# Regular path: how the exponentiated attention weights reach the Vector engine's message products, with the semaphore counts between ScalarE and VectorE

A Trainium2 kernel in raw Bass, reviewed for correctness before it was run.

## The reference

~~~python
import numpy as np
import jax
import jax.numpy as jnp
def _softmax(x, axis=-1):
    return jax.nn.softmax(x, axis=axis)
def _gelu(x):
    return jax.nn.gelu(x, approximate=True)
def _silu(x):
    return jax.nn.silu(x)
def _sigmoid(x):
    return jax.nn.sigmoid(x)
def _layernorm(x, axis=-1, eps=1e-05):
    m = jnp.mean(x, axis=axis, keepdims=True)
    v = jnp.var(x, axis=axis, keepdims=True)
    return (x - m) / jnp.sqrt(v + eps)
def _scatter_add(tgt, idx, src, axis=0):
    return tgt.at[idx].add(src)
def _segment_sum(src, seg, n):
    return jax.ops.segment_sum(src, seg, n)
kernel_name = 'mk_gnn_resnorm_d2_gnn_r16_fe69d6'
def setup_inputs(seed: int=0):
    np.random.seed(seed)
    _w = jnp.asarray
    def _rec_inputs():
        import jax
        import jax.numpy as jnp
        _gk = jax.random.key(seed)
        x = -0.0004402 + 1 * jax.random.normal(jax.random.fold_in(_gk, 1), (6250, 16), jnp.float32)
        src = jax.random.randint(jax.random.fold_in(_gk, 2), (200000,), 0, 6250, jnp.int32)
        dst = jax.random.randint(jax.random.fold_in(_gk, 3), (200000,), 0, 6250, jnp.int32)
        _o = jnp.argsort(dst, stable=True)
        src = src[_o]
        dst = dst[_o]
        edge_attr_16 = -3.57403e-05 + 0.999761 * jax.random.normal(jax.random.fold_in(_gk, 12), (200000, 16), jnp.float32)
        return (x, src, dst, edge_attr_16)
    x, src, dst, edge_attr_16 = _rec_inputs()
    def _L0_gnn_setup():
        import jax, jax.numpy as jnp
        import numpy as np
        N_NODES = 1875
        N_EDGES = 18750
        IN_FEATS = 16
        OUT_FEATS = 16
        EDGE_DIM = 16
        key = jax.random.key(seed)
        ks = jax.random.split(key, 8)
        feat = jax.random.normal(ks[0], (N_NODES, IN_FEATS), dtype=jnp.float32)
        efeat = jax.random.normal(ks[1], (N_EDGES, EDGE_DIM), dtype=jnp.float32)
        W_msg = jax.random.normal(ks[2], (EDGE_DIM, IN_FEATS * OUT_FEATS), dtype=jnp.float32) * 0.1
        b_msg = jnp.zeros((IN_FEATS * OUT_FEATS,), dtype=jnp.float32)
        W_attn = jax.random.normal(ks[3], (EDGE_DIM, IN_FEATS * OUT_FEATS), dtype=jnp.float32) * 0.1
        b_attn = jnp.zeros((IN_FEATS * OUT_FEATS,), dtype=jnp.float32)
        src = jax.random.randint(ks[4], (N_EDGES,), 0, N_NODES, dtype=jnp.int32)
        dst = jax.random.randint(ks[5], (N_EDGES,), 0, N_NODES, dtype=jnp.int32)
        return {'feat': feat, 'efeat': efeat, 'W_msg': W_msg, 'b_msg': b_msg, 'W_attn': W_attn, 'b_attn': b_attn, 'src': src, 'dst': dst}
    _L0_gnn_all = _L0_gnn_setup()
    _L0_gnn_in = {k: v for k, v in _L0_gnn_all.items() if k in ('W_msg', 'b_msg', 'W_attn', 'b_attn')}
    del _L0_gnn_all
    def _L1_gnn_setup():
        import jax, jax.numpy as jnp
        import numpy as np
        N_NODES = 6250
        N_EDGES = 200000
        D_FEAT = 16
        key = jax.random.key(seed)
        k1, k2, k3 = jax.random.split(key, 3)
        x = jax.random.normal(k1, (N_NODES, D_FEAT), dtype=jnp.float32)
        edge_index = jax.random.randint(k2, (2, N_EDGES), 0, N_NODES, dtype=jnp.int64)
        edge_attr = jax.random.normal(k3, (N_EDGES, D_FEAT), dtype=jnp.float32)
        return {'x': x, 'edge_index': edge_index, 'edge_attr': edge_attr}
    _L1_gnn_all = _L1_gnn_setup()
    _L1_gnn_in = {k: v for k, v in _L1_gnn_all.items() if k in ()}
    del _L1_gnn_all
    return {'x': x, 'src': src, 'dst': dst, 'edge_attr_16': edge_attr_16, 'L0_gnn_W_msg': _L0_gnn_in['W_msg'], 'L0_gnn_b_msg': _L0_gnn_in['b_msg'], 'L0_gnn_W_attn': _L0_gnn_in['W_attn'], 'L0_gnn_b_attn': _L0_gnn_in['b_attn']}
def reference(x, src, dst, edge_attr_16, L0_gnn_W_msg, L0_gnn_b_msg, L0_gnn_W_attn, L0_gnn_b_attn):
    import jax
    import jax.numpy as jnp
    def _L0_gnn_ref(feat, efeat, W_msg, b_msg, W_attn, b_attn, src, dst):
        import jax, jax.numpy as jnp
        import numpy as np
        N_NODES = 1875
        N_EDGES = 18750
        IN_FEATS = 16
        OUT_FEATS = 16
        EDGE_DIM = 16
        N, in_f = feat.shape
        E = efeat.shape[0]
        w_m = (efeat @ W_msg + b_msg).reshape(E, in_f, -1)
        w_a = (efeat @ W_attn + b_attn).reshape(E, in_f, -1)
        h_src = feat[src][:, :, None]
        e1 = w_m * h_src
        e2 = w_a * h_src
        seg_max = jax.ops.segment_max(e2, dst, num_segments=N)
        ex = jnp.exp(e2 - seg_max[dst])
        denom = jax.ops.segment_sum(ex, dst, num_segments=N)
        attn = ex / denom[dst]
        ft = jax.ops.segment_sum(e1 * attn, dst, num_segments=N)
        return ft.sum(axis=1)
    def _L1_gnn_ref(x, edge_index, edge_attr):
        import jax, jax.numpy as jnp
        import numpy as np
        N_NODES = 6250
        N_EDGES = 200000
        D_FEAT = 16
        nb_node = x.shape[0]
        dst = edge_index[1]
        sums = jax.ops.segment_sum(edge_attr, dst, num_segments=nb_node)
        counts = jax.ops.segment_sum(jnp.ones((edge_attr.shape[0],), dtype=edge_attr.dtype), dst, num_segments=nb_node)
        denom = jnp.where(counts > 0, counts, jnp.ones_like(counts))
        return sums / denom[:, None]
    edge_index = jnp.stack([src, dst])
    x = _layernorm(x + _L0_gnn_ref(x, edge_attr_16, L0_gnn_W_msg, L0_gnn_b_msg, L0_gnn_W_attn, L0_gnn_b_attn, src, dst), axis=-1)
    x = _layernorm(x + _L1_gnn_ref(x, edge_index, edge_attr_16), axis=-1)
    return x
_drawn_inputs = setup_inputs
def setup_inputs(seed=0):
    import zlib
    import numpy as np
    out = dict(_drawn_inputs(seed))
    spreads = {'L0_gnn_b_msg': (0.0, 0.1), 'L0_gnn_b_attn': (0.0, 0.1)}
    factors = {}
    for name, (base, spread) in spreads.items():
        noise = np.random.default_rng([zlib.crc32(name.encode()), seed]).standard_normal(out[name].shape)
        drawn = base * np.exp(spread * noise) if base else spread * noise
        out[name] = jnp.asarray(drawn.astype(out[name].dtype))
    for name, factor in factors.items():
        out[name] = (out[name] * factor).astype(out[name].dtype)
    return out
~~~

## The kernel before

This version passed the check below.

Parts that the change does not touch are left out, as marked.

~~~python
import concourse.bass as bass
from concourse import mybir
from contextlib import ExitStack
import math
N = 6250
E = 200000
L = 8
NC = 49
NP = 128 * NC
EB = 512
NB = 391
EC = 1563
EP = 128 * EC
CH = 32
NQ = 49
NT = 239
NS = NT
ARENA = 47824
RC = 240
NR = 128 * RC
RW = 64
DW = 640
MW = 640
ZROW = NR + RC
K = 100
BIG = -1.0e35
NONE = 100000.0
PADS = -1.0e25
LOW = -3.0e38
WIDE = 880.0
NQE = 4
# ... lines 32 to 40 left out
FULL = plan(lambda t: min(EC, 64 + 8 * t))
RCAPS = [56, 45, 43, 41, 40, 40, 39, 38, 38, 37, 37, 36, 36, 35, 35, 35, 34, 34, 34, 33, 33, 33, 32, 32, 32, 32, 31, 31, 31,
         30, 30, 30, 30, 29, 29, 29, 28, 28, 28, 27, 27, 26, 26, 25, 25, 24, 23, 22]
RANKS = [1, 2, 3, 4, 5, 0] + list(range(6, NC - 1))
CAPS = [38] + [RCAPS[x] for x in RANKS]
CAND = 8
RK1 = NC - 1
MAIN = NC - 13
REST = NC - MAIN
BATCH = [(0, REST - 4), (REST - 4, REST - 2), (REST - 2, REST)]
DEG = [c + c % 2 for c in CAPS]
BINS = 64
LOB, HB = 21, 26
NBT = NB + 5
FAKE = 32 * (NP - N)
HALF = [0] + [12 + math.ceil(5.5 * math.sqrt(32 * c)) for c in range(1, NC + 1)]
WLO = max(h - 32 * c for c, h in enumerate(HALF))
CUTC = [1, CAND + 1, 28, NC + 1]
RUNLO = [WLO + 32 * c - HALF[c] for c in CUTC[0:3]]
RUNHI = [WLO + 32 * (c - 1) + HALF[c - 1] for c in CUTC[1:4]]
PART = [sum(c >= x for x in CUTC[1:3]) for c in range(NC + 1)]
BY_ACT = [c for c in range(1, NC + 1) if c % 5 in (2, 4)]
BY_DVE = [c for c in range(1, NC + 1) if c not in BY_ACT]
def sizes(d):
    return min((s for s in ([8] * e + [6] * f for e in range(9) for f in range(4)) if sum(s) == d), key=len)
GRP, FIRST, LAST = [], [], []
# ... lines 67 to 71 left out
NGR = len(GRP)
PAIR, FROM = [], []
# ... lines 74 to 77 left out
RING = 64
AT, OLD, at, held = [], [], 0, []
for g in range(NGR):
# ... lines 81 to 85 left out
    AT.append(at)
    OLD.append(max(over) if over else None)
    at += n
STEPS, MADE, USED, p, c = [], {}, {}, 0, 0
while c < NGR:
    i = len(STEPS)
    cons = c if MADE.get(LAST[GRP[c][0]], i) < i else None
    spare = cons is not None and p < NGR and i % 12 == 6 and c + 1 < NGR and p > LAST[GRP[c + 1][0]]
    prod = p if not spare and p < NGR and (OLD[p] is None or USED.get(OLD[p], i) <= i - 2) else None
    STEPS.append((prod, cons))
    if prod is not None:
        MADE[p] = i
        p += 1
    if cons is not None:
        USED[c] = i
        c += 1
CUTS = [(0, 16), (16, 32), (32, RK1)]
FR = 80
FAT, FOLD, at, held = [], [], 0, []
for g in range(NGR):
# ... lines 106 to 108 left out
    over = [h for h, lo, m in held if lo < at + n and at < lo + m] + [LAST[k - 4]] * (k >= 4)
    held = [(h, lo, m) for h, lo, m in held if h not in over] + [(g, at, n)]
    FAT.append(at)
    FOLD.append(max(over) if over else None)
    at += n
SEGS = [[g] for g in range(LAST[0] + 1)]
for g in range(LAST[0] + 1, NGR):
    if GRP[g][0] < NC - 1 and g > FIRST[GRP[g][0]] and FAT[g] > FAT[g - 1]:
        SEGS[-1].append(g)
    else:
        SEGS.append([g])
HMS = [x + 1 for x, seg in enumerate(SEGS) for g in seg]
FINS = {USED[LAST[k]]: k for k in range(NC)}
NST = len(STEPS) + 4
NORMS = [p for p, c in STEPS].index(FIRST[MAIN + 4] + 2)
ADDS = [c for p, c in STEPS[-8:] if p is None]
def KEPT(n):
    return (n + 1) // 2
def gnn_kernel(nc, xt, dst, src, ea, eat, es, wc, cst, cst2, out):
    f32, bf16, i32 = mybir.dt.float32, mybir.dt.bfloat16, mybir.dt.int32
    ALU, ACT, AX = mybir.AluOpType, mybir.ActivationFunctionType, mybir.AxisListType
    RECD = nc.dram_tensor("rec_d", [EP, RW], i32, kind="Internal").ap()
    RTD = nc.dram_tensor("rt_d", [NR, 4], f32, kind="Internal").ap()
    NIDD = nc.dram_tensor("nid_d", [NR + 2], f32, kind="Internal").ap()
    E0D = nc.dram_tensor("e0_d", [NR], f32, kind="Internal").ap()
    CND = nc.dram_tensor("cn_d", [NR], f32, kind="Internal").ap()
    MKD = nc.dram_tensor("mk_d", [RC, MW], f32, kind="Internal").ap()
    FLD = nc.dram_tensor("fl_d", [2, RC], f32, kind="Internal").ap()
    FLGD = nc.dram_tensor("flg_d", [RC, L * 128], bf16, kind="Internal").ap()
    YD = nc.dram_tensor("y_d", [NP, 32], f32, kind="Internal").ap()
    DTD = nc.dram_tensor("dt_d", [ZROW + 1, DW], f32, kind="Internal").ap()
    ctx = ExitStack()
    with ctx:
        def sb(name, shape, dt=f32):
            return ctx.enter_context(nc.sbuf_tensor(name, shape, dt))
        def sem(name):
            return ctx.enter_context(nc.semaphore(name))
        AR = sb("AR", [128, ARENA])
        def arena(lowest=0):
            used = [lowest]
            def take(shape, dt=f32):
                size = math.prod(shape[1:])
                words = size // 2 if dt == bf16 else size
                lo = used[0]
                used[0] += words + words % 2
                assert used[0] <= ARENA, used[0]
                x = AR[0:shape[0], lo:lo + words]
                x = x if dt == f32 else x.bitcast(dt)
                dims = "abcd"[:len(shape) - 1]
                if len(shape) > 2:
# ... lines 159 to 163 left out
        CUM = prep([128, HB, RK1])
        KI = prep([128, RK1], i32)
        OHK = prep([128, RK1, NC])
        RH = prep([128, RK1, 2, NC])
        OHQ = prep([128, RK1, 128])
        ONES = prep([128, 128])
        FB = prep([128, NB])
        JK = prep([128, 512])
        WF = prep([17, 512])
        WD = prep([17, 512])
        FLW = prep([1, 512], bf16)
        WH = prep([17, 3, 512], bf16)
        WSQ = prep([17, 512])
        BK = prep([128, EB])
        WRUN = [prep([128, hi - lo]) for lo, hi in zip(RUNLO, RUNHI)]
        FI, FF = WRUN[1][0:1, 0:NB].bitcast(i32), WRUN[2][0:1, 0:NB]
        JK2 = prep([128, 512])
        JKA = prep([128, 2, 512])
        CS2 = prep([128, 352])
        NB05, SCL, OFS, KKC = (CS2[:, 50 * x:50 * x + 50] for x in range(4))
        WWC, PADM, RPOS = CS2[:, 200:250], CS2[:, 250:299], CS2[:, 300:300 + NC]
        RAW = prep([128, 50])
        RAT = prep([128, 50])
        E5 = prep([128, 1])
        RI = prep([128, 3], i32)
        R0 = prep([128, 1], i32)
        SRC0 = prep([128, CAPS[0]], i32)
        KEY, KT, HOT = (prep([128, CAND]) for _ in range(3))
        KM, EC0 = (prep([128, 1]) for _ in range(2))
        RK = prep([128, RK1])
        WV = prep([1, 4])
        QE = EC // NQE + 1
        XLO = 16 * FR + 17 * max(DEG[0::3])
        XL = arena(XLO)([125, 800])
        chk = arena(XLO + 800)
        EAL = chk([128, 2, 16 * QE])
        SQ = chk([128, 2, 16, QE + 1], bf16)
        NRM = sb("NRM", [128, 8])
        WID = sb("WID", [1, 4])
        SELN = sb("SELN", [128, 1])
        SELD = sb("SELD", [128, 1])
        E0I = sb("E0I", [128, NC], i32)
        CS = sb("CS", [128, 884])
        IDN, TRI, E127 = CS[:, 0:128], CS[:, 128:256], CS[:, 256:257]
        NVAL, RID, IO8 = CS[:, 257:307], CS[:, 307:547], CS[:, 547:555]
        SENT, ONE = CS[0:1, 555:557], CS[0:1, 557:685]
        IOTA, CAPB = CS[:, 692:820], CS[:, 820 + LOB:820 + LOB + HB]
        KO = CS[:, 868:868 + CAND]
        IDB = sb("IDB", [128, 128], bf16)
        BC = sb("BC", [128, 50])
        QF = sb("QF", [128, 50])
        QI = sb("QI", [128, 50], i32)
        EM = gen([128, 3, L * 512])
        BF = RH.rearrange("p c v k -> p (c v k)")[:, 0:4096].rearrange("p (b e) -> p b e", b=8)
        CB = sb("CB", [128, 50])
        SS = sb("SS", [128, 50])
        DG = sb("DG", [128, NC])
        T1 = gen([128, NC])
        TI = gen([128, NC], i32)
        TJ = gen([128, NC], i32)
        NRW = gen([128, NC])
        INC = gen([128, NC])
        OFF = gen([128, 1])
        NV = gen([128, NC, 4])
        TOT = sb("TOT", [1, 1], i32)
        SI = gen([128, NC], i32)
        GI = gen([128, NC], i32)
# ... lines 231 to 233 left out
        GJ = gen([128, NC], i32)
        GK = gen([128, NC], i32)
        ZR = gen([128, RC])
        FLGT = EM[0:120, 0, 0:1024].bitcast(bf16).rearrange("p (h j r) -> p h j r", h=2, j=L)
        M1 = EM[:, 2, 0:960]
        RT = EM[:, 2, 960:1920].rearrange("p (c w) -> p c w", w=4)
        F4 = EM[:, 2, 1920:2880].rearrange("p (w c) -> p w c", w=4)
        F5 = EM[:, 2, 2880:3840].rearrange("p (w c) -> p w c", w=4)
        CX = gen([4, 132])
        CT = gen([4, 128])
        CY = gen([128, 4])
# ... lines 245 to 247 left out
        RE = gen([128, RC])
        RCN = gen([128, RC])
        RN = gen([128, RC])
        TN = gen([120, 2, 130])
        TE = gen([120, 2, 128])
        TC = gen([120, 2, 128])
        MKT = gen([120, 2, MW])
        FLT = gen([120, 2, 2])
        FLG2 = gen([128, 2, 2, RC])
        NID = gen([128, RC])
        E0 = gen([128, RC], i32)
        CNT = gen([128, RC])
        INV = EM[:, 0, 2176:4096].rearrange("p (c j) -> p c j", j=L)
        VAL = gen([128, RC, L])
        FLO = gen([128, RC, L])
        DI = gen([128, DW])
        WS = sb("WS", [K, 512], bf16)
        chunks = [(4096 * q, min(CH, EC - CH * q)) for q in range(NQ)]
        SR = gen([128, EC], i32)
        RB = gen([128, 2, CH, RW])
        REC = gen([128, 4, L * RW])
        HM = gen([128, 2, L * 16])
        LT = sb("LT", [K, 3, L * 128], bf16)
        MA = gen([128, 1024])
        MX = gen([128, 256])
        MF = gen([128, 256])
        MT = gen([128, 2, 256])
        MK = gen([128, 3, MW])
        MC = gen([128, RC, 4])
        U = gen([128, 4, 128])
        UA = gen([128, 128])
        DNS = gen([128, 4, DW])
        EV = gen([128, 3, L * 16])
        GC = 7
        NG = NC // GC
        EMF = EM[:, :, :].rearrange("p b e -> p (b e)")
        DTT = EMF[:, 0:2 * GC * DW].rearrange("p (b c w) -> p b c w", b=2, w=DW)
        RR = EMF[:, 2 * GC * DW:2 * GC * DW + 256 * GC]
        FLR = EMF[0:120, 0:4 * DW].rearrange("p (h k w) -> p h k w", h=2, w=DW)
        FXS = EMF[0:120, 4 * DW:6 * DW].rearrange("p (h w) -> p h w", w=DW)
        QW = 2 * RC
        SCR = [EMF[:, 4096 + QW * i:4096 + QW * i + QW] for i in range(16)]
        RSH = gen([128, 2, RC + 1])
        CSH = gen([128, 3, 2, RC + 1])
        RBF = RB[:, :, :, :].rearrange("p b c w -> p (b c w)")
        LN, TP = RBF[:, 0:256 * GC], RBF[:, 256 * GC:512 * GC]
        VALF = VAL[:, :, :].rearrange("p c j -> p (c j)")
        FT, SA = (VALF[:, 16 * NC * k:16 * NC * k + 16 * NC].rearrange("p (c k) -> p c k", k=16) for k in range(2))
        XN = gen([128, NC, 16])
        Y = gen([128, NC, 16])
        Y2 = gen([128, NC, 16])
        ST = gen([128, 4, NC])
        RCN2 = gen([128, NC])
        HGF = reg([128, 16 * FR])
# ... lines 302 to 304 left out
        XE = reg([128, 17 * sum(xtop)], i32)
        RM = reg([128, max(DEG), 16])
        XP = reg([128, roff[1] + max(DEG[1::2]), K], bf16)
        VLD = reg([128, BINS])
        FLR2 = reg([128, 2, BINS])
        MXC = reg([128, 2, 28])
        CM = reg([128, 2, NC])
        RRT = reg([128, 256])
        TPT = reg([128, 256])
        DNR = reg([128, 512])
        FT2 = reg([128, 2, 16])
        OUTR = reg([128, NC, 32])
        RCG = reg([128, NC])
        DEGR = reg([128, NC])
        POS = reg([128, NC])
        NODE = reg([128, NC], i32)
        EMR = reg([128, RING * 512])
        PKI, DGI = (EMR[:, 64 * x:64 * x + NC].bitcast(i32) for x in range(2))
        YN = reg([128, NC, 32])
        spare = XP[:, max(DEG[MAIN - 1:]):roff[1], :].rearrange("p j k -> p (j k)").bitcast(f32)
        XNN = spare[:, 0:16 * NC].rearrange("p (c w) -> p c w", w=16)
        STN = spare[:, 16 * NC:19 * NC].rearrange("p (x c) -> p x c", c=NC)
        STI = spare[:, 16 * NC:19 * NC].bitcast(i32).rearrange("p (x c) -> p x c", c=NC)
        STS = spare[:, 19 * NC:19 * NC + 3 * REST].rearrange("p (x c) -> p x c", c=REST)
        SSI = spare[:, 19 * NC:19 * NC + 3 * REST].bitcast(i32).rearrange("p (x c) -> p x c", c=REST)
        YS = CS[:, 128:128 + 16 * REST].rearrange("p (c w) -> p c w", w=16)
        SQS = YN[:, 0:REST, 0:16]
        YB = YN[:, :, 0:16]
        SUF = sb("SUF", [128, HB])
        CNTB = sb("CNTB", [128, HB])
        LASTP = sb("LASTP", [128, HB + 1])
        VIO = sb("VIO", [128, 1])
        RCL = sb("RCL", [128, REST])
        PW = ctx.enter_context(nc.psum_tensor("PW", [128, 4, 512], f32))
        PTB = ctx.enter_context(nc.psum_tensor("PTB", [128, L * 128], bf16))
        PX = ctx.enter_context(nc.psum_tensor("PX", [128, 3, 512], f32))
        PMB = PX[:, 0, :]
        PWF = PW[:, :, :].rearrange("p b x -> p (b x)")
        OH = PWF[:, 512:512 + HB * RK1].rearrange("p (b c) -> p b c", c=RK1)
        DGC, QFR, KF, PK, FE1 = (PWF[:, 1760 + RK1 * x:1760 + RK1 * x + RK1] for x in range(5))
        BASE = PWF[:, 2000:2000 + HB]
        PDN = PX[:, 1:3, :].rearrange("p b e -> p (b e)")
        PDR = PX[:, 2, :]
        PAIRS = [PW[:, 0:2, :], PW[:, 2:4, :]]
        EXP = PX[:, 0:2, :].rearrange("p b e -> p (b e)")
        names = """d_cs d_f d_w d_w2 d_sr d_i0 d_ini d_sc0 d_rl d_s1 d_tl d_mkd d_out d_xn d_fl d_fg d_lr d_fx
            v_hm v_ev v_x1 v_x3 v_tot v_id v_hist v_perm v_tab v_low v_M v_sa v_ln v_p v_pc v_q v_blk v_q0 v_e0 v_c a_c d_b0 d_wr d_c2 v_srch v_rr v_tr v_rb v_w v_gi
            v_mult v_tree v_rmax v_scan v_gm v_sub v_ex v_fx v_e v_var v_fin
            p_f p_o p_x p_y p_t p_T p_W p_mT p_S p_MB p_sum p_lr p_fx p_hist p_perm p_g
            a_w a_T a_exp a_mc a_dn a_z a_u a_r a_m a_ex a_fx
            g_m g_b d_sc d_x a_sq p_sq p_c p_v v_nrm a_x a_p a_out d_y d_yl d_yz v_xm d_xg v_ys d_ou v_ad""".split()
        S = {n: sem(n) for n in names}
        d_xi = [sem(f"d_xi{i}") for i in range(2)]
# ... lines 358 to 383 left out
        def hg_sem(g):
            k, j0, n, a = GRP[g]
            return d_h0[a] if k == 0 else d_hl[a] if k == NC - 1 else d_h[k % 4]
        def hg_count(g):
            k, j0, n, a = GRP[g]
            if k in (0, NC - 1):
                return 16 * min(n, CAPS[k] - j0)
            return 16 * sum(CAPS[x] for x in range(1, k + 1) if x % 4 == k % 4)
        def em(g, lo=0, hi=None):
            hi = GRP[g][2] if hi is None else hi
            return EMR[:, 512 * (AT[g] + lo):512 * (AT[g] + hi)]
        def feat(g, lo=0, hi=None):
            k, j0, n, a = GRP[g]
            hi = n if hi is None else hi
            return HGF[:, 16 * (FAT[g] + lo):16 * (FAT[g] + hi)]
        def edge(k):
# ... lines 400 to 540 left out
        def _(g):
# ... lines 542 to 567 left out
            def gather(k, h):
                j0, n = GRP[h][1:3]
                for j in range(j0, min(j0 + n, CAPS[k])):
                    at = xoff[k % 3] + 17 * j
                    node = SRC0[:, j:j + 1] if k == 0 else XE[:, at:at + 1]
                    g.indirect_dma_start(feat(h, j - j0, j - j0 + 1), None, xt,
                                         bass.IndirectOffsetOnAxis(ap=node, axis=0)).then_inc(hg_sem(h), 16)
# ... lines 575 to 587 left out
            def regular():
# ... lines 589 to 596 left out
                def feats(k):
                    g.wait_ge(d_xe[k % 3], 16 * (k // 3 + 1))
                    for h in range(FIRST[k] + (k == 1), LAST[k] + 1):
                        if FOLD[h] is not None:
                            g.wait_ge(S["v_mult"], FROM[FOLD[h] + 1])
                        if h == FIRST[k] + 1 and k + 1 < NC:
# ... lines 603 to 648 left out
                for b, (lo, hi) in enumerate(BATCH):
                    if hi < REST:
# ... lines 651 to 654 left out
                        norm(lo, hi)
                    else:
                        g.wait_ge(S["v_ys"], 1)
                    if b == 0:
# ... lines 659 to 744 left out
        def _(a):
            a.wait_ge(S["d_w"], 16)
            a.activation(WH[:, 0, :], WF[:, :], ACT.Copy).then_inc(S["a_w"], 1)
            a.wait_ge(S["v_w"], 1)
            a.activation(WH[:, 1, :], WD[:, :], ACT.Copy).then_inc(S["a_w"], 1)
            a.activation(WSQ[:, :], WF[:, :], ACT.Square).then_inc(S["a_sq"], 1)
            a.wait_ge(S["d_x"], 16)
# ... lines 752 to 776 left out
            def regular():
                def evac(g):
                    n = GRP[g][2]
                    a.wait_ge(S["p_T"], g + 1)
                    if g >= 3:
                        a.wait_ge(S["p_W"], FROM[g - 2])
                    a.activation(LT[:, g % 3, 0:128 * n], PTB[0:K, 0:128 * n], ACT.Copy).then_inc(S["a_T"], 1)
                def sums(k):
                    a.wait_ge(S["p_g"], LAST[k] + 1)
                    if k >= 1:
                        a.wait_ge(S["v_fin"], k)
                    a.activation(DNR, PDR, ACT.Copy).then_inc(S["a_dn"], 1)
                def result(k):
                    a.wait_ge(S["v_fin"], k + 1)
                    a.activation(OUTR[:, k, 0:16], FT2[:, k % 2, :], ACT.Copy, scale=POS[:, k:k + 1]).then_inc(S["a_out"], 1)
                def weights(g):
                    k, j0, n, x = GRP[g]
                    return em(g).rearrange("p (x a o) -> p x a o", a=2, o=16)[:, :, 0, :], 8 * n, CM[:, 1, k:k + 1]
                def half(w):
                    return EXP[:, 0:16 * w].rearrange("p (x o) -> p x o", o=16)
                def first(k):
                    d = DEG[k]
# ... lines 799 to 802 left out
                    h = upper(edge(k))
                    a.activation(part(k, 0, 96).rearrange("p j (x w) -> p j x w", x=2)[:, :, :, 0:16], twice(h), ACT.Copy)\
                     .then_inc(S["a_p"], 1)
                    a.activation(part(k, 80, 96), h, ACT.Copy).then_inc(S["a_p"], 1)
                def second(k):
                    a.wait_ge(S["v_x1"], k + 1)
                    if k >= 2:
                        a.wait_ge(S["p_T"], LAST[k - 2] + 1)
                    a.activation(part(k, 0, 96).rearrange("p j (x w) -> p j x w", x=2)[:, :, :, 16:32], twice(upper(RM[:, 0:DEG[k], :])),
                                 ACT.Copy).then_inc(S["a_p"], 1)
                a.wait_ge(S["g_m"], 6)
                first(0)
                second(0)
                evac(0)
                evac(1)
                for i in range(NST + 1):
                    p, c = STEPS[i] if i < len(STEPS) else (None, None)
                    for k in range(1, NC):
                        if p == FIRST[k] - 4:
                            first(k)
                        if p == FIRST[k] - 3:
                            second(k)
                    if i - 2 in FINS:
                        sums(FINS[i - 2])
                    if c is not None:
                        x, w, shift = weights(c)
                        a.wait_ge(S["v_M"], GRP[c][0] + 1)
                        if c >= 1:
                            a.wait_ge(S["v_gm"], 2 * c)
                        a.activation(half(w), x[:, 0:w, :], ACT.Exp, bias=shift).then_inc(S["a_x"], 1)
                        a.wait_ge(S["a_x"], 2 * c + 1)
                        a.activation(x, x, ACT.Exp, bias=shift).then_inc(S["a_exp"], 1)
                    if c is not None:
                        a.wait_ge(S["a_exp"], c + 1)
                        a.wait_ge(S["v_gm"], 2 * c + 1)
                        a.activation(half(w), x[:, w:2 * w, :], ACT.Copy).then_inc(S["a_x"], 1)
                    if p is not None and p + 2 < NGR:
                        evac(p + 2)
                    if FINS.get(i - 4, NC) < NC - 2:
                        result(FINS[i - 4])
                lo, hi = BATCH[2]
                for x in range(2):
                    a.wait_ge(S["v_var"], x + 1)
                    a.activation(STS[:, 2, lo:hi], STS[:, 1, lo:hi], ACT.Sqrt).then_inc(S["a_z"], 1)
            def general():
                a.wait_ge(S["v_srch"], 1)
                def evac(t):
                    a.wait_ge(S["p_T"], t + 1)
                    if t >= 3:
                        a.wait_ge(S["p_W"], 4 * (t - 3) + 4)
                    a.activation(LT[0:48, t % 3, :], PTB[0:48, :], ACT.Copy).then_inc(S["a_T"], 1)
                def same(t):
                    a.wait_ge(d_mk[t % 3], 16 * (t // 3 + 1))
                    a.activation(UA[:, :], MK[:, t % 3, 0:128], ACT.Abs, bias=NID[:, t:t + 1], scale=-1.0)\
                     .then_inc(S["a_u"], 1)
                    a.wait_ge(S["a_u"], 2 * t + 1)
                    a.activation(U[:, t % 4, :], UA[:, :], ACT.Relu, bias=1.0, scale=-1.0).then_inc(S["a_u"], 1)
                    a.wait_ge(S["a_u"], 2 * t + 2)
                a.wait_ge(S["g_b"], 8)
                def product(t, j):
                    a.wait_ge(S["v_hm"], t + 1)
                    a.wait_ge(S["p_W"], 4 * t + 2)
                    for i in range(16):
                        x = a.activation(EM[:, t % 3, 512 * j + 32 * i:512 * j + 32 * i + 32],
                                         PW[:, j, 32 * i:32 * i + 32], ACT.Copy,
                                         scale=HM[:, t % 2, 16 * j + i:16 * j + i + 1])
                    x.then_inc(S["a_m"], 1)
                def sums(u):
                    a.wait_ge(S["p_sum"], u + 1)
                    if u >= 4:
                        a.wait_ge(d_st[u % 4], 16 * (u // 4))
                    a.activation(DNS[:, u % 4, :], PDN[:, 0:DW], ACT.Copy).then_inc(S["a_dn"], 1)
                def weights(t, nt, pace):
                    if t + 2 < nt:
# ... lines 877 to 884 left out
                    if t < nt:
                        a.wait_ge(S["v_scan"], 2 * t + 2)
                        a.activation(MC[:, t, :].rearrange("p (h k) -> p h k", k=2),
                                     MT[:, t % 2, :].rearrange("p (h r) -> p h r", r=128)[:, :, 0:128:127], ACT.Copy)\
                         .then_inc(S["a_mc"], 1)
                        v = EM[:, t % 3, :].rearrange("p (x a o) -> p x a o", a=2, o=16)[:, :, 0, :]
                        a.wait_ge(S["v_sub"], 2 * t + 2)
                        a.activation(v, v, ACT.Exp).then_inc(S["a_exp"], 1)
                evac(0)
                evac(1)
# ... lines 895 to 901 left out
                a.wait_ge(S["p_fx"], 1)
                a.activation(FXS[:, :, :], PW[0:120, :, :].rearrange("p (h b) w -> p h (b w)", h=2)[:, :, 0:DW], ACT.Copy)\
                 .then_inc(S["a_fx"], 1)
                for g in range(NG):
# ... lines 906 to 920 left out
        def _(pe):
# ... lines 922 to 955 left out
            def regular():
# ... lines 957 to 979 left out
                def gsum(g, lo, hi):
                    k, j0, n, a = GRP[g]
                    half = n // 2
                    if g in ADDS:
                        n = half + KEPT(half)
                    for j in range(lo, min(hi, n)):
                        if j == 0:
                            if a == 0 and k >= 1:
                                pe.wait_ge(S["a_dn"], k)
                            pe.wait_ge(S["a_exp"], g + 1)
                            pe.wait_ge(S["v_gm"], 2 * g + 1)
                        if j == half:
                            if g in ADDS:
                                pe.wait_ge(S["v_ad"], ADDS.index(g) + 1)
                            else:
                                pe.wait_ge(S["v_gm"], 2 * g + 2)
                        x = em(g, j, j + 1).rearrange("p (i a o) -> p a i o", a=2, o=16)
                        i = pe.matmul(PDR, IDN, x, start=(a == 0 and j == 0),
                                      stop=(g == LAST[k] and j == n - 1))
# ... lines 999 to 1004 left out
                for i in range(NST):
                    p, c = STEPS[i] if i < len(STEPS) else (None, None)
                    nx = STEPS[i + 1][0] if i + 1 < len(STEPS) else None
                    old = STEPS[i - 1][1] if 1 <= i <= len(STEPS) else None
                    ahead = [(p, x) for x in range(2, GRP[p][2] // 2)] if p is not None else []
                    ahead += [(nx, 0), (nx, 1)] if nx is not None else []
                    for x in range(4):
                        if x < len(ahead):
                            W(*ahead[x])
                        if old is not None:
                            gsum(old, 2 * x, 2 * x + 2)
                        if x == 1 and p is not None and p + 2 < NGR:
                            T(p + 2)
            def general():
# ... lines 1019 to 1053 left out
                def gsum(t, *slots):
                    for j in slots:
                        if j == 0:
                            if t >= 1:
                                pe.wait_ge(S["a_dn"], t)
                            pe.wait_ge(S["v_gm"], 2 * t + 1)
                            pe.matmul(PDN[:, 512:DW], U[:, t % 4, :], EV[:, t % 3, :], start=True, stop=True)\
                              .then_inc(S["p_S"], 1)
                        if j == 4:
                            pe.wait_ge(S["v_gm"], 2 * t + 2)
                        em = EM[:, t % 3, 512 * j:512 * j + 512].rearrange("p (i a o) -> p a i o", a=2, o=16)
                        i = pe.matmul(PDN[:, 0:512], U[:, t % 4, :], em, start=(j == 0), stop=(j == L - 1))
                        if j == L - 1:
                            i.then_inc(S["p_sum"], 1)
# ... lines 1068 to 1101 left out
                for h in range(2):
                    for c in range(5):
                        for k in range(2):
                            to = PMB[:, RC * (1 - k) + 120 * h:RC * (1 - k) + 120 * h + 120] if c == 4 else \
                                PW[:, c // 2 + 2 * (1 - k), RC * (c % 2) + 120 * h:RC * (c % 2) + 120 * h + 120]
                            i = pe.transpose(to, FLR[:, h, k, 128 * c:128 * c + 128], CS[0:120, 0:120])
                i.then_inc(S["p_lr"], 1)
                pe.wait_ge(S["v_fx"], 1)
                for h in range(2):
                    for c in range(5):
                        of = (SCR[12], SCR[13], SCR[14])[c // 2]
                        at = (RC * (c % 2) if c < 4 else 0) + 120 * h
                        i = pe.transpose(PW[0:120, 2 * h + c // 4, 128 * (c % 4):128 * (c % 4) + 128], of[:, at:at + 120], IDN)
                i.then_inc(S["p_fx"], 1)
            fork(pe, regular, general)
        @block.vector
        def _(v):
            chain = [0]
            lk = ctx.enter_context(nc.semaphore("v_link"))
# ... lines 1121 to 1156 left out
            M = CAND + 1
# ... lines 1158 to 1256 left out
            def regular():
# ... lines 1258 to 1291 left out
                        v.wait_ge(hg_sem(g), hg_count(g))
                    if lo == FIRST[k]:
                        v.wait_ge(S["v_ev"], k + 1)
                    n = sum(GRP[g][2] for g in range(lo, hi))
                    h = feat(lo, 0, n).rearrange("p (j i) -> p j i", i=16)
                    v.tensor_tensor(h, h, FLR2[:, k % 2, j0:j0 + n].unsqueeze(2).broadcast_to([128, n, 16]), ALU.max)\
                     .then_inc(S["v_hm"], 1)
                def mult(s):
                    g, j = PAIR[s]
                    k = GRP[g][0]
                    if j == 0:
                        v.wait_ge(S["v_hm"], HMS[g])
                        if OLD[g] is not None:
                            v.wait_ge(S["p_g"], OLD[g] + 1)
                    v.wait_ge(S["p_W"], s + 1)
                    w = PAIRS[s % 2].rearrange("p j (i c) -> p (j i) c", c=32)
                    hb = feat(g, j, j + 2).unsqueeze(2).broadcast_to([128, 32, 32])
                    x = s - FROM[FIRST[k]]
                    v.tensor_tensor_reduce(em(g, j, j + 2).rearrange("p (x c) -> p x c", c=32), w, hb, 1.0, LOW, ALU.mult, ALU.max,
                                           accum_out=MXC[:, k % 2, x:x + 1]).then_inc(S["v_mult"], 1)
                def collapse(k):
                    n = FROM[LAST[k] + 1] - FROM[FIRST[k]]
                    v.wait_ge(S["v_mult"], FROM[LAST[k] + 1])
                    link(v.tensor_reduce(CM[:, 0, k:k + 1], MXC[:, k % 2, 0:n], AX.X, ALU.max))
                    v.tensor_scalar(CM[:, 1, k:k + 1], CM[:, 0, k:k + 1], -1.0, None, ALU.mult).then_inc(S["v_M"], 1)
                def gm(g, h):
                    w = 8 * GRP[g][2]
                    v.wait_ge(S["a_x"], 2 * g + 1 + h)
                    y = em(g).rearrange("p (x a o) -> p x a o", a=2, o=16)[:, w * h:w * h + w, 1, :]
                    v.tensor_tensor(y, y, EXP[:, 0:16 * w].rearrange("p (x o) -> p x o", o=16), ALU.mult).then_inc(S["v_gm"], 1)
                def pairs(g):
                    half = GRP[g][2] // 2
                    keep = KEPT(half)
                    v.wait_ge(S["a_exp"], g + 1)
                    v.wait_ge(S["v_gm"], 2 * g + 2)
                    sums = em(g, half, 2 * half - keep)
                    v.tensor_tensor(sums, sums, em(g, half + keep, 2 * half), ALU.add).then_inc(S["v_ad"], 1)
                def mean(k):
                    v.wait_ge(S["v_ev"], k + 1)
                    v.tensor_reduce(OUTR[:, k, 16:32], edge(k).rearrange("p j i -> p i j"), AX.X, ALU.add).then_inc(S["v_sa"], 1)
                def weigh(k):
                    v.wait_ge(S["a_dn"], k + 1)
                    if k >= 2:
                        v.wait_ge(S["a_out"], k - 1)
                    d = DNR
                    link(v.reciprocal(RRT, d[:, 0:256]))
                    link(v.tensor_tensor(TPT, d[:, 256:512], RRT, ALU.mult))
                    v.tensor_reduce(FT2[:, k % 2, :], TPT.rearrange("p (i o) -> p o i", o=16), AX.X, ALU.add).then_inc(S["v_fin"], 1)
                def wide(z):
                    return z.unsqueeze(2).broadcast_to([128, z.shape[1], 16])
                def spread(sq, st):
                    link(v.tensor_reduce(st[:, 0, :], sq, AX.X, ALU.add))
                    return v.tensor_scalar(st[:, 1, :], st[:, 0, :], 1.0 / 16, 1.0e-5, ALU.mult, ALU.add)
                def inverse_root(st, bits):
                    link(v.tensor_scalar(bits[:, 0, :], bits[:, 1, :], 1, None, ALU.logical_shift_right))
                    link(v.tensor_scalar(bits[:, 2, :], bits[:, 0, :], -1.0, 1597463007.0, ALU.mult, ALU.add))
                    for _ in range(3):
# ... lines 1349 to 1418 left out
                for i in range(NST):
                    p, c = STEPS[i] if i < len(STEPS) else (None, None)
                    nx = STEPS[i + 1][0] if i + 1 < len(STEPS) else None
                    ahead = [FROM[p] + x for x in range(GRP[p][2] // 2)] if p is not None else []
                    for s in ahead[0:2]:
                        mult(s)
                    if c is not None:
                        gm(c, 0)
                    for s in ahead[2:4]:
                        mult(s)
                    if p is not None and p == LAST[GRP[p][0]]:
                        collapse(GRP[p][0])
                    if c is not None:
                        gm(c, 1)
                        if c in ADDS:
                            pairs(c)
                    if nx is not None:
                        k = GRP[nx][0]
                        if k in (0, NC - 1):
                            floors(nx, nx + 1)
                        elif nx == FIRST[k]:
                            for seg in SEGS:
                                if GRP[seg[0]][0] == k:
                                    floors(seg[0], seg[-1] + 1)
                    if p is not None:
                        for k in range(1, NC):
                            if p == max(FIRST[k] - 6, 0):
# ... lines 1446 to 1459 left out
            def general():
# ... lines 1461 to 1608 left out
                def scans(t, nt, pace):
# ... lines 1610 to 1647 left out
                    if t >= 1:
                        v.wait_ge(S["a_exp"], t)
                        x = EM[:, (t - 1) % 3, :].rearrange("p (x a o) -> p x a o", a=2, o=16)
                        for h in range(2):
                            y = x[:, 64 * h:64 * h + 64, :, :]
                            v.tensor_tensor(y[:, :, 1, :], y[:, :, 1, :], y[:, :, 0, :], ALU.mult).then_inc(S["v_gm"], 1)
                    if t < nt:
                        v.wait_ge(S["p_MB"], t + 1)
                        sub(t, 0)
                def summed(nt):
                    v.wait_ge(S["v_gm"], 2 * nt)
                    v.wait_ge(S["a_mc"], nt)
                    v.wait_ge(S["p_sum"], nt)
# ... lines 1661 to 1735 left out
def kernel(**inputs):
# ... lines 1737 to 1766 left out
    c = np.arange(50)
    half = np.array(HALF, np.float32)
    act = np.isin(c, BY_ACT)
    cst2 = np.zeros((128, 352), np.float32)
    cst2[:, 0:50] = 0.5 - (p[:, None] * NC + c)
    cst2[:, 50:100] = np.where(act, -0.5, 1.0)
    cst2[:, 100:150] = 32 * c - half + np.where(act, half, 0.0) - EB
    cst2[:, 150:200] = np.where(act | (c == 0), 0.0, -2 * half)
    cst2[:, 200:250] = np.where(c == 0, 1.0, 4 * half * half)
    cst2[:, 300:300 + NC] = [-1] + RANKS
    cst2[:, 250:299] = p[:, None] * NC + np.arange(NC) < N
    nc = bacc.Bacc("TRN2", target_bir_lowering=False, num_devices=1)
    arrays, args = {}, []
    for name, a in (("xt", xt), ("dst", dstp), ("src", srcp), ("ea", eap), ("eat", eat), ("es", es), ("wc", wc), ("cst", cst), ("cst2", cst2)):
        a = np.ascontiguousarray(a)
        arrays[f"in_{name}"] = a
        args.append(nc.dram_tensor(f"in_{name}", a.shape, mybir.dt.from_np(a.dtype), kind="ExternalInput").ap())
    o = nc.dram_tensor("out_0", (N, 16), mybir.dt.float32, kind="ExternalOutput").ap()
# ... lines 1785 to 1788 left out
~~~

## The change

For each group of edge slots, ScalarE exponentiates the attention logits and VectorE multiplies the messages by the resulting weights, in two halves. The first half still goes through the PSUM staging area `EXP`, so that VectorE can start while ScalarE exponentiates the whole group in place in SBUF. The second half now reads those in-place weights directly, so ScalarE's copy of them into `EXP` is removed. `a_x` then rises once per group instead of twice, and ScalarE may refill `EXP` as soon as the previous group's first product has finished.

~~~diff
--- before.py
+++ after.py
@@ -827,16 +827,12 @@
                     if c is not None:
                         x, w, shift = weights(c)
                         a.wait_ge(S["v_M"], GRP[c][0] + 1)
                         if c >= 1:
-                            a.wait_ge(S["v_gm"], 2 * c)
+                            a.wait_ge(S["v_gm"], 2 * c - 1)
                         a.activation(half(w), x[:, 0:w, :], ACT.Exp, bias=shift).then_inc(S["a_x"], 1)
-                        a.wait_ge(S["a_x"], 2 * c + 1)
+                        a.wait_ge(S["a_x"], c + 1)
                         a.activation(x, x, ACT.Exp, bias=shift).then_inc(S["a_exp"], 1)
-                    if c is not None:
-                        a.wait_ge(S["a_exp"], c + 1)
-                        a.wait_ge(S["v_gm"], 2 * c + 1)
-                        a.activation(half(w), x[:, w:2 * w, :], ACT.Copy).then_inc(S["a_x"], 1)
                     if p is not None and p + 2 < NGR:
                         evac(p + 2)
                     if FINS.get(i - 4, NC) < NC - 2:
                         result(FINS[i - 4])
@@ -1315,11 +1311,16 @@
                     link(v.tensor_reduce(CM[:, 0, k:k + 1], MXC[:, k % 2, 0:n], AX.X, ALU.max))
                     v.tensor_scalar(CM[:, 1, k:k + 1], CM[:, 0, k:k + 1], -1.0, None, ALU.mult).then_inc(S["v_M"], 1)
                 def gm(g, h):
                     w = 8 * GRP[g][2]
-                    v.wait_ge(S["a_x"], 2 * g + 1 + h)
-                    y = em(g).rearrange("p (x a o) -> p x a o", a=2, o=16)[:, w * h:w * h + w, 1, :]
-                    v.tensor_tensor(y, y, EXP[:, 0:16 * w].rearrange("p (x o) -> p x o", o=16), ALU.mult).then_inc(S["v_gm"], 1)
+                    y = em(g).rearrange("p (x a o) -> p x a o", a=2, o=16)[:, w * h:w * h + w, :, :]
+                    if h == 0:
+                        v.wait_ge(S["a_x"], g + 1)
+                        powers = EXP[:, 0:16 * w].rearrange("p (x o) -> p x o", o=16)
+                    else:
+                        v.wait_ge(S["a_exp"], g + 1)
+                        powers = y[:, :, 0, :]
+                    v.tensor_tensor(y[:, :, 1, :], y[:, :, 1, :], powers, ALU.mult).then_inc(S["v_gm"], 1)
                 def pairs(g):
                     half = GRP[g][2] // 2
                     keep = KEPT(half)
                     v.wait_ge(S["a_exp"], g + 1)
~~~

## The check

The check is the build for the chip, then a run in the instruction-level simulator with its race detector on. The run must end, and the outputs must be finite and agree with the reference within bounds. The ways it can end:

A. it passes
B. a data race: two accesses to the same memory (SBUF, PSUM or DRAM) that nothing orders, a PSUM bank conflict among them
C. a semaphore race: a wait that different increments can meet, or an increment or clear that is not ordered with a wait and can change what the wait sees
D. deadlock or hang: instructions wait on each other for ever, whether the build finds the cycle, the simulator stops, or the run times out
E. NaN or inf turns up in an output or on the way
F. wrong values: finite, but they differ from the reference by more than the check allows
G. a read of memory that was never written or still holds another tile's data, or an access out of bounds
H. the build refuses the kernel: no space, an operand or instruction that the hardware rules do not allow, or a check of the builder such as low-precision accumulation
I. the chip stops the program with an error

## The review, before the run

**`EXP` (two PSUM banks).** ScalarE writes it once per group. Only `gm(g, 0)` reads it.
- Read after write: `v.wait_ge(S["a_x"], g + 1)`. ScalarE raises `a_x` once per consumed group, and groups come in order (`c += 1` in `STEPS`), so group g's first Exp is increment g+1.
- Write after read: `gm(c-1, 0)` is `v_gm` increment 2(c-1)+1 = 2c-1, which is exactly the new `a.wait_ge(S["v_gm"], 2 * c - 1)`. For c=1 the wait is 1, the first product of group 0. `gm(c-1, 1)` no longer touches `EXP`, so the weaker wait suffices.
- Size: w = 8n, and 16w = 128n ≤ 1024 words for n = 8, which fits two banks. `PDR` is the third bank of `PX`, so no bank is newly shared.

**In-place Exp on `x`.** The first Exp reads `x[:, 0:w, :]`. The second overwrites it after `a.wait_ge(S["a_x"], c + 1)`, which only that first Exp can bring to its value.

**Second half in SBUF.** `gm(g, 1)` reads `y[:, :, 0, :]` after `v.wait_ge(S["a_exp"], g + 1)`, the completion of the in-place Exp. The messages `y[:, :, 1, :]` came from `mult` on VectorE itself. The chain is `v_mult` → `collapse` → `v_M` → ScalarE → `a_exp`, so the same-engine hazard is covered by semaphores. ScalarE then moves to group c+1, whose ring slots differ from any live group's.

**First half against the in-place Exp.** `gm(g, 0)` writes the a=1 runs while ScalarE may still write the interleaved a=0 runs. The bytes are disjoint, and the passing version had the same overlap.

**Ring reuse.** `mult` waits for `p_g` of `OLD[g]`. PE's `gsum` waits for `a_exp`, then `v_gm` 2g+1, then at `j == half` either `v_gm` 2g+2 or `v_ad`. `pairs` itself waits for 2g+2 before it raises `v_ad`. The new read in `gm(g, 1)` therefore ends before its slots can be overwritten. `pairs` also overwrites a=0 weights, but only after that read.

**Lost transitive ordering: the place that deserves the least trust.** ScalarE used to observe `gm(c, 0)` inside step c and `gm(c-1, 1)` before it. It now lags behind that.
- `evac` waits on `p_T` and `p_W`.
- `sums` waits on `p_g` and `v_fin`.
- `result` waits on `v_fin`.
- `second` waits on `v_x1` and `p_T`.
- The Exp waits on `v_M` for `CM`.
- The waits of `first` are not shown. It also runs in an early step where c is None, when no `v_gm` wait exists, so there its ordering must already come from its own semaphores.

VectorE loses nothing that `gm(g, 1)` itself needs. The removed Copy directly followed the in-place Exp, which `gm(g, 1)` still waits for.

**Counts.** `v_gm` still rises by two per group, so the waits on it in PE and `pairs` keep their meaning. The shown `a_x` waits all use the new count. A stale 2g-style wait in unseen code would hang, but none is visible. The general path shows no use of `a_x`. Each of these semaphores has a single incrementing engine working in order.

**Deadlock.** Each new wait names the same or an earlier event than the one it replaces. Step i on ScalarE needs `gm(c-1, 0)` from an earlier VectorE step and a `collapse` from an earlier step (`MADE.get(...) < i`). No cycle is added.

**Operands and numerics.** `y` keeps four dimensions, and indexing a=1 or a=0 gives [128, w, 16] on both sides. The general path already uses the same form: `y[:, :, 1, :], y[:, :, 1, :], y[:, :, 0, :]`. Both SBUF inputs start at partition 0, so the Trainium skill's "VectorE: DVE Perf Modes" hazard for inputs in different quadrants does not arise. The removed Copy was fp32 to fp32, so the second product gets the same values. `x`, `w` and `shift` remain defined where used.

Chances: A 94%, B 2%, C 1%, D 1.5%, E 0.3%, F 0.6%, G 0.2%, H 0.3%, I 0.1%.

Forecast: A.

## The result

The version passed the check. It also gave the right result on a Trainium2 chip.

## Which parts matter

Each of these was run through the same check:

- the change without its part at lines 831 to 838 (from `a.wait_ge(S["v_gm"], 2 * c)`) of the kernel before: failed with a data race ("RaceCondition: Single-core race (core 0) / WRITE(PX) without proper synchronization with prior op WRITE(PX) which is Activation instruction #46, but this WRITE is only synchronized with Activation instructions through #45. / Prior Instruction I-15746 : ACT Activation wait:S[v_gm]>=1 out=[dt.float32@PX_set:[[1536, 128], [1, 1024]]] in=[dt.float32@AR_set+14976:[[47824, 128], [32, 64], [1, 16]], 0, 1, 0] func=ActivationFunctionType.Copy  update:S[a_x]++1")
- the change without its part at lines 1319 to 1321 (from `v.wait_ge(S["a_x"], 2 * g + 1 + h)`) of the kernel before: deadlocked ("DeadlockException: Deadlock detected! / simulate(): machine quiescent with 13 timeline(s) still parked — deadlock: /   core 0 I-15754: parked on SemWait { wait: SyncWait { sync_type: semaphore, id: 152, ant_name: Some("v_gm"), wait_mode: sem_ge_imm, wait_value: Some(3), wait_reg: None }, receive_overhead_ns: 8 }")

## Why

The change holds because both sides of the `EXP` handshake were recounted together, and the second product got a signal that covers exactly what it now reads.

**`EXP` refill on ScalarE.** `gm(c-1, 0)` is now the only reader of group c-1's powers in `EXP`. VectorE raises `v_gm` twice per group, so that product is increment 2(c-1)+1 = 2c-1. The new `a.wait_ge(S["v_gm"], 2 * c - 1)` waits for it. It also orders the two ScalarE writes of `EXP`: Exp of group c-1, then `a_x` = c, then `gm(c-1, 0)`, then `v_gm` = 2c-1, then Exp of group c. By the same count, a wait of 2c-2 would let the refill start before that read ends (not run).

**Fill seen by VectorE.** `a_x` rises once per group, so group g's Exp brings it to g+1. `v.wait_ge(S["a_x"], g + 1)` can be met by no earlier write. ScalarE's in-place Exp waits for the same event with `a.wait_ge(S["a_x"], c + 1)`.

**Second product.** It reads the a=0 runs of the ring, finished by the in-place Exp, after `v.wait_ge(S["a_exp"], g + 1)`. The in-place Exp of group g+1 may overlap this read but uses other slots. `mult` refills a ring slot only after `p_g` of `OLD[g]`, and PE's sums of a group's second half follow `v_gm` 2g+2, directly or through `pairs`.

**First run with a part left out (old ScalarE, new VectorE).** It failed with a data race on `PX`. The earlier write is a Copy with `wait:S[v_gm]>=1`. The old code's wait is 2c+1, so c = 0: this is group 0's Copy of the second half.
- In the old pair of sides, `gm(0, 1)` waited for `a_x` = 2, which the Copy raised. `v_gm` = 2 therefore implied that the Copy was done.
- The new `gm(0, 1)` waits for `a_exp` = 1 and reads SBUF, so `v_gm` = 2 proves only the in-place Exp, which stands directly before the Copy in ScalarE's code.
- The tool says the same: ordered "through #45", while the Copy is #46. The next write of `EXP` is group 1's Exp, behind `v_gm` ≥ 2.

The Copy and the counts of the old ScalarE side thus do not fit the new `gm`.

**Second run with a part left out (new ScalarE, old VectorE).** It deadlocked, with a wait for `v_gm` ≥ 3 among the parked ones. In code order, ScalarE has Exp of group 0 (`a_x` = 1), Exp of group 1 (needs `v_gm` ≥ 1, gives `a_x` = 2), then Exp of group 2 (needs `v_gm` ≥ 3). VectorE has `gm(0, 0)` (needs `a_x` ≥ 1), `gm(0, 1)` (needs 2), then `gm(1, 0)` (needs 3, gives `v_gm` = 3).
- Group 1's Exp releases `gm(0, 1)`, so `v_gm` becomes 2.
- Exp of group 2 then waits for `gm(1, 0)`, and `gm(1, 0)` waits for the third `a_x`, which only Exp of group 2 raises.
- By this count `gm(0, 1)` also read group 1's powers from `EXP`; the run stopped before any output was compared, so wrong values were not shown.

**Not settled.** The deadlock message prints one of 13 parked timelines. PE's `gsum` of group 1 also waits for `v_gm` ≥ 3, so the printed line alone does not name the engine. ScalarE also lost indirect knowledge of VectorE's progress. The pass says nothing it relied on is missing, but some waits, such as those in `first`, are among the lines left out. No run isolates the choice of 2c-1 against 2c. Whether the kernel got faster is not shown.

## On a chip

The version gave the right result on a Trainium2 chip, so what stays open is mainly speed. The Trainium skill's "SBUF — State Buffer" says a VectorE instruction with two SBUF inputs contends with a GpSimd instruction that reads SBUF; by the code, the second product now has two SBUF inputs where one used to come from PSUM. Nothing shown measures that cost.

## The review in hindsight

The forecast was right, and counting decided it: "`gm(c-1, 0)` is `v_gm` increment 2(c-1)+1 = 2c-1, which is exactly the new" wait, together with one `a_x` per group and `a_exp` for the in-place weights. Its remark that a stale 2g-style `a_x` wait would hang is borne out by the run that kept the old VectorE waits.

One small gap: the review lists read-after-write and write-after-read on `EXP`, but not ScalarE's successive writes to it. The first run with a part left out failed on two writes of `PX`; by the code, both are ScalarE's. The two orderings the review lists imply the missing one, so the conclusion stands, but it deserved its own line.

The place it trusted least, lost transitive ordering on ScalarE, was a sensible choice, since the weaker wait and the removed Copy both reduce what ScalarE has observed. The review could not close `first`, whose waits are left out above; the check reported no race there.

## What to carry to other kernels

When a hand-over between two engines loses one of its steps, recount every wait on that semaphore on both sides: with only one side changed, this kernel raced one way and deadlocked the other. When a consumer changes the signal it waits for, ask which earlier operations its own completion used to prove; a later wait on it may have rested on one of them. List pairs of writes by an engine such as ScalarE to the same buffer as well, since the race detector asks for their ordering too.
